# A change to a kernel

A Trainium2 kernel in raw Bass. Each change is traced through the code before it is run; then its result is given, and at the end why.

## The inputs

From the reference program:

~~~python
kernel_name = 'mk_adj_resnorm_d4_adj_r2_c87d3d'
~~~

The reference program's inputs, by name, type and shape:

~~~text
x: float32 [128, 64, 384]
adj: float32 [128, 64, 64]
L0_gnn_Wq: float32 [384, 384]
L0_gnn_Wk: float32 [384, 384]
L0_gnn_Wv: float32 [384, 384]
L0_gnn_bv: float32 [384]
L0_gnn_Wo: float32 [384, 384]
L0_gnn_bo: float32 [384]
L1_gnn_Wq: float32 [384, 384]
L1_gnn_bq: float32 [384]
L1_gnn_Wk: float32 [384, 384]
L1_gnn_bk: float32 [384]
L1_gnn_Wv: float32 [384, 384]
L1_gnn_bv: float32 [384]
L1_gnn_beta: float32 []
L2_gnn_Wl: float32 [2, 384, 384]
L2_gnn_bl: float32 [2, 384]
L2_gnn_Ws: float32 [2, 384, 384]
L2_gnn_bs: float32 [2, 384]
L2_gnn_Wr: float32 [2, 384, 384]
L2_gnn_br: float32 [2, 384]
L2_gnn_ln_w: float32 [2, 384]
L2_gnn_ln_b: float32 [2, 384]
L3_gnn_Wq: float32 [384, 384]
L3_gnn_Wk: float32 [384, 384]
L3_gnn_Wv: float32 [384, 384]
L3_gnn_bv: float32 [384]
L3_gnn_Wo: float32 [384, 384]
L3_gnn_bo: float32 [384]
~~~

## The kernel

This version passes the check below. Parts that the changes do not touch are left out, as marked.

~~~python
from contextlib import ExitStack
import concourse.bass as bass
from concourse import mybir
F32 = mybir.dt.float32
F32R = mybir.dt.float32r
ALU = mybir.AluOpType
ACT = mybir.ActivationFunctionType
AX = mybir.AxisListType
P = 128
NODES = 64
D = 384
KT = D // P
HEADS = 12
PAIRS = HEADS // 2
GPU = P // NODES
UNITS = 4
ROWS = P * UNITS
LN_EPS = 1e-5
LN_EPS_INNER = 1e-12
MASKED = -9000000000000000.0
SPLIT = ((0, 0), (1, 0), (0, 1))
def counted(value):
    return not isinstance(value, int) or value > 0
def inside(index, count):
    return not isinstance(index, int) or 0 <= index < count
def over_groups(eng, groups, group):
    pairs = groups // 2
    for par in range(2):
        group(par, 0, par)
    with eng.Fori(1, pairs - 1) as pair:
        for par in range(2):
            group(pair * 2 + par, pair, par)
    for par in range(2):
        group(groups - 2 + par, pairs - 1, par)
class Shared:
    def __init__(self, nc, ctx, first_mats):
        def sb(name, shape, dt=F32):
            return ctx.enter_context(nc.sbuf_tensor(name, shape, dt))
        self.ones = sb("ones", [P, P])
        self.ident = sb("ident", [P, P])
        self.pick = sb("pick", [P, P], F32R)
        self.mhalf = sb("mhalf", [P, 1])
        self.epst = sb("epst", [P, 1])
        self.epsi = sb("epsi", [P, 1])
        self.v2 = [sb(f"v2{b}", [P, UNITS * GPU, PAIRS, 64]) for b in range(2)]
        self.k4 = [sb(f"k4{b}", [P, GPU, KT, 4, NODES]) for b in range(2)]
        self.raw = [sb(f"raw{m}", [P, KT, D]) for m in range(4)]
        self.s_raw = [nc.alloc_semaphore(f"s_raw{m}") for m in range(4)]
        self.loads = [0] * 4
        c_const = nc.alloc_semaphore("c_const")
        c_zero = nc.alloc_semaphore("c_zero")
        c_pick = nc.alloc_semaphore("c_pick")
        with nc.Block() as block:
            @block.sync
            def _(sp):
                self.load(sp, first_mats)
            @block.gpsimd
            def _(pool):
                nc.gpsimd.memset(self.ones[:, :], 1.0).then_inc(c_const, 1)
                nc.gpsimd.memset(self.mhalf[:, :], -0.5).then_inc(c_const, 1)
                nc.gpsimd.memset(self.epst[:, :], LN_EPS).then_inc(c_const, 1)
                nc.gpsimd.memset(self.epsi[:, :], LN_EPS_INNER).then_inc(c_const, 1)
                pool.wait_ge(c_const, 4)
                nc.gpsimd.affine_select(out=self.ident[:, :], in_=self.ones[:, :], compare_op=ALU.is_equal, fill=0.0,
                                        base=0, pattern=[[-1, P]], channel_multiplier=1).then_inc(c_const, 1)
                for b in range(2):
                    nc.gpsimd.memset(self.k4[b][:, :, :, :, :], 0.0).then_inc(c_zero, 1)
            @block.vector
            def _(dve):
                nc.vector.memset(self.pick[:, :].bitcast(F32), 0.0).then_inc(c_pick, 1)
                dve.wait_ge(c_pick, 1)
                dve.wait_ge(c_const, 4)
                for row in (0, 32):
                    nc.vector.tensor_copy(self.pick[row:row + 1, :], self.ones[row:row + 1, :]).then_inc(c_const, 1)
                for b in range(2):
                    nc.vector.memset(self.v2[b][:, :, :, :], 0.0).then_inc(c_zero, 1)
    def load(self, sp, mats, free=None):
        for m, mat in enumerate(mats):
# ... lines 79 to 82 left out
class Pass:
    def __init__(self, nc, ctx, tag):
        self.nc, self.ctx, self.tag, self.sems = nc, ctx, tag, []
    def sb(self, name, shape, dt=F32):
        return self.ctx.enter_context(self.nc.sbuf_tensor(f"{self.tag}_{name}", shape, dt))
    def ps(self, name, shape):
        return self.ctx.enter_context(self.nc.psum_tensor(f"{self.tag}_{name}", shape, F32))
    def sem(self, name):
        self.sems.append(self.nc.alloc_semaphore(f"{self.tag}_{name}"))
        return self.sems[-1]
def attention_pass(nc, tag, src, dst, adj, weights, scale, transposed, wo, bv, bo, beta, edge_factor, groups,
                   shared, next_mats):
    units = groups * UNITS
    mats, row_bias_cols = weights
    NM = len(mats)
# ... lines 98 to 100 left out
    dst_u = dst.rearrange("(i u p) d -> i u p d", u=UNITS, p=P)
    with ExitStack() as ctx:
        a = Pass(nc, ctx, tag)
        W = [a.sb(f"w{m}", [P, 2, KT, D], F32R) for m in range(NM)]
        ident, raw, s_raw = shared.ident, shared.raw, shared.s_raw
        mhalf, epst = shared.mhalf, shared.epst
        loaded = [16 * n for n in shared.loads]
        bvs = a.sb("bvs", [P, PAIRS, 64])
        bos = a.sb("bos", [P, D])
        qkb = a.sb("qkb", [P, 2, KT])
        betas = a.sb("betas", [P, 1])
        xa = a.sb("xa", [P, UNITS, D])
        xT = [a.sb(f"xT{b}", [P, 2, KT, ROWS], F32R) for b in range(2)]
        edge = [a.sb(f"edge{b}", [P, UNITS, NODES]) for b in range(2)]
        off = a.sb("off", [P, UNITS, NODES])
        sbias = [a.sb(f"sbias{b}", [P, UNITS, NODES]) for b in range(2)]
        qT = [a.sb(f"qT{b}", [P, KT, ROWS]) for b in range(2)]
        kT = [a.sb(f"kT{b}", [P, KT, ROWS]) for b in range(2)]
        v2, k4 = shared.v2, shared.k4
        sc = [a.sb(f"sc{b}", [P, HEADS, NODES]) for b in range(2)]
        pr = [a.sb(f"pr{b}", [P, HEADS, NODES]) for b in range(2)]
        st = [a.sb(f"st{b}", [P, 6, HEADS]) for b in range(2)]
        pT = [a.sb(f"pT{b}", [P, PAIRS, P]) for b in range(2)]
        oT = [a.sb(f"oT{b}", [P, 2, KT, P], F32R if wo else F32) for b in range(2)]
        xr = [a.sb(f"xr{b}", [P, D]) for b in range(2)]
        res = [a.sb(f"res{b}", [P, D]) for b in range(2)]
        ln = [a.sb(f"ln{b}", [P, 10]) for b in range(2)]
        yo = [a.sb(f"yo{b}", [P, D]) for b in range(2)]
        ps_s = a.ps("ps_s", [P, 2 * 512])
        ps_t = a.ps("ps_t", [P, 2 * 512])
        ps_o = a.ps("ps_o", [P, 512])
        ps_y = a.ps("ps_y", [P, 512])
        ps_p = [a.ps(f"ps_p{b}", [P, 512]) for b in range(2)]
        ps_w = [*ps_p, ps_o, ps_y]
        s_small = a.sem("s_small")
        c_zero = a.sem("c_zero")
        pe_w, act_w, dve_w = a.sem("pe_w"), a.sem("act_w"), a.sem("dve_w")
        s_xa = a.sem("s_xa")
        s_edge = [a.sem(f"s_edge{b}") for b in range(2)]
        s_xr = [a.sem(f"s_xr{b}") for b in range(2)]
        s_out = [a.sem(f"s_out{b}") for b in range(2)]
        pe_x, pe_p, pe_s, pe_t, pe_o, pe_y = (a.sem(x) for x in ("pe_x", "pe_p", "pe_s", "pe_t", "pe_o", "pe_y"))
        act_x, act_qk, act_v, act_e, act_pT, act_o = (
            a.sem(x) for x in ("act_x", "act_qk", "act_v", "act_e", "act_pT", "act_o"))
        dve_x, dve_off, dve_bias, dve_k4, dve_sc, dve_mx, dve_mn, dve_sum, dve_inv, dve_o = (
            a.sem(x) for x in ("dve_x", "dve_off", "dve_bias", "dve_k4", "dve_sc", "dve_mx", "dve_mn",
                               "dve_sum", "dve_inv", "dve_o"))
        dve_m0, dve_rinv, dve_res, dve_bn, dve_mv, dve_y = (
            a.sem(x) for x in ("dve_m0", "dve_rinv", "dve_res", "dve_bn", "dve_mv", "dve_y"))
        pool_sub, pool_p, pool_ve, pool_rs, pool_v, pool_xr = (
            a.sem(x) for x in ("pool_sub", "pool_p", "pool_ve", "pool_rs", "pool_v", "pool_xr"))
        n_small = 2 + (bo is not None) + (2 if row_bias_cols else 0) + (beta is not None)
        steps = NM * KT
        AHEAD = (("q", 0), ("x", 0), ("q", 1), ("q", 2), ("x", 1), ("k", 0), ("k", 1), ("k", 2), ("x", 2),
                 ("v", 0), ("v", 1), ("v", 2), ("v", 3))
        BETWEEN = (((), (0,), (1, 2)), ((), (3,), (4, 5)), ((6,), (7,), (8, 9)), ((10,), (11,), (12,)))
        def exists(i, pos):
            return inside(i + (2 if AHEAD[pos][0] == "x" else 1), groups)
        def bank_of(par, pos):
            return ps_p[(par + pos) % 2]
# ... lines 161 to 169 left out
        def _(sp):
            sp.dma_start(xa[:, :, :], src_g[0]).then_inc(s_xa, 16)
            sp.wait_ge(c_zero, 1)
            for odd in range(2):
                heads = bv.rearrange("(a h o d) -> a h o d", a=1, o=2, d=32)[:, :, odd, :]
                sp.dma_start(bvs[64 * odd:64 * odd + 64, :, 32 * odd:32 * odd + 32],
                             heads.to_broadcast([64, PAIRS, 32])).then_inc(s_small, 16)
            if bo is not None:
                sp.dma_start(bos[:, :], bo.rearrange("(a d) -> a d", a=1).to_broadcast([P, D])).then_inc(s_small, 16)
            for j, b in enumerate(row_bias_cols or ()):
                sp.dma_start(qkb[:, j, :], b.rearrange("(t p) -> p t", p=P),
                             allow_slow_non_contiguous=True).then_inc(s_small, 16)
            if beta is not None:
                sp.dma_start(betas[:, :], beta.to_broadcast([P, 1])).then_inc(s_small, 16)
            sp.dma_start(edge[0][:, :, :], adj_g[0]).then_inc(s_edge[0], 16)
            sp.wait_ge(pe_x, KT)
            sp.dma_start(xa[:, :, :], src_g[1]).then_inc(s_xa, 16)
            shared.load(sp, next_mats, lambda m: sp.wait_ge(dve_w, KT * min(m + 1, NM)))
            def store(n, i, s):
                if inside(n, units):
                    sp.wait_ge(dve_y, n + 1)
                    sp.dma_start(dst_u[i, s], yo[s % 2][:, :]).then_inc(s_out[s % 2], 16)
            def group(i, pair, par):
                for s in range(UNITS):
                    n = i * UNITS + s
                    if s == 0 and inside(i + 1, groups):
                        if counted((i - 1) * UNITS + UNITS):
                            sp.wait_ge(dve_sc, (i - 1) * UNITS + UNITS)
                        sp.dma_start(edge[1 - par][:, :, :], adj_g[i + 1]).then_inc(s_edge[1 - par], 16)
                    if s == 0 and inside(i + 2, groups):
                        sp.wait_ge(pe_x, KT * (i + 2))
                        sp.dma_start(xa[:, :, :], src_g[i + 2]).then_inc(s_xa, 16)
                    if counted(n - 1):
                        sp.wait_ge(dve_res, n - 1)
                    sp.dma_start(xr[s % 2][:, :], src_u[i, s]).then_inc(s_xr[s % 2], 16)
                    if s >= 2:
                        store(n - 2, i, s - 2)
                    else:
                        store(n - 2, i - 1, s + 2)
            over_groups(sp, groups, group)
            store(units - 2, groups - 1, 2)
            store(units - 1, groups - 1, 3)
            for b in range(2):
                sp.wait_ge(s_out[b], 16 * (units // 2))
        @block.gpsimd
        def _(pool):
            def rstd(n, b):
                if inside(n, units):
                    pool.wait_ge(dve_mv, n + 1)
                    nc.gpsimd.tensor_tensor(ln[b][:, 8:9], ln[b][:, 7:8], epst[:, :], ALU.add).then_inc(pool_ve, 1)
                    pool.wait_ge(pool_ve, n + 1)
                    nc.gpsimd.tensor_tensor(ln[b][:, 9:10], ln[b][:, 8:9], mhalf[:, :], ALU.pow).then_inc(pool_rs, 1)
            def value_bias(n, par, s):
                pool.wait_ge(act_v, n + 1)
                got = v2[par][:, GPU * s:GPU * s + GPU, :, :]
                nc.gpsimd.tensor_tensor(got, got, bvs[:, :, :].unsqueeze(1).to_broadcast([P, GPU, PAIRS, 64]),
                                        ALU.add).then_inc(pool_v, 1)
            def output_bias(n, count, b):
                if not inside(n, units) or bo is None:
                    return
                pool.wait_ge(s_xr[b], 16 * (count + 1))
                nc.gpsimd.tensor_tensor(xr[b][:, :], xr[b][:, :], bos[:, :], ALU.add).then_inc(pool_xr, 1)
            pool.wait_ge(s_small, 16 * n_small)
            def group(i, pair, par):
                for s in range(UNITS):
                    n, b = i * UNITS + s, s % 2
                    rstd(n - 2, b)
                    pool.wait_ge(dve_mx, n + 1)
                    if counted(2 * (n - 1)):
                        pool.wait_ge(pe_t, 2 * (n - 1))
                    nc.gpsimd.tensor_tensor(pr[b][:, :, :], sc[b][:, :, :],
                                            st[b][:, 0, :].unsqueeze(2).to_broadcast([P, HEADS, NODES]),
                                            ALU.subtract).then_inc(pool_sub, 1)
                    value_bias(n, par, s)
                    output_bias(n - 1, pair * 4 + 2 * par + (s - 1) // 2, (s - 1) % 2)
                    pool.wait_ge(dve_rinv, n + 1)
                    nc.gpsimd.tensor_tensor(pr[b][:, :, :], pr[b][:, :, :],
                                            st[b][:, 5, :].unsqueeze(2).to_broadcast([P, HEADS, NODES]),
                                            ALU.mult).then_inc(pool_p, 1)
            over_groups(pool, groups, group)
            output_bias(units - 1, units // 2 - 1, 1)
            rstd(units - 2, 0)
            rstd(units - 1, 1)
        @block.tensor
        def _(pe):
            if transposed:
                for m in range(NM):
                    pe.wait_ge(s_raw[m], loaded[m])
                    for t in range(KT):
# ... lines 259 to 261 left out
                        for o in range(KT):
                            last = nc.tensor.transpose(ps_w[step % 4][:, o * P:(o + 1) * P],
                                                       raw[m][:, o, t * P:(t + 1) * P], ident[:, :])
                        last.then_inc(pe_w, 1)
            def rows_T(g, t, bank):
                for u in range(UNITS):
                    last = nc.tensor.transpose(bank[:, u * P:(u + 1) * P], xa[:, u, t * P:(t + 1) * P], ident[:, :])
                last.then_inc(pe_x, 1)
            def ahead(i, par, pos):
                if not exists(i, pos):
# ... lines 272 to 274 left out
                if kind == "x":
                    if counted(KT * (at + 2) + o + 1):
                        pe.wait_ge(dve_x, KT * (at + 2) + o + 1)
                elif kind == "v":
                    if counted(UNITS * (at + 1) + o + 1):
                        pe.wait_ge(act_v, UNITS * (at + 1) + o + 1)
                else:
                    if counted(6 * (at + 1) + (3 if kind == "k" else 0) + o + 1):
                        pe.wait_ge(act_qk, 6 * (at + 1) + (3 if kind == "k" else 0) + o + 1)
                kind, o = AHEAD[pos]
                if kind == "x":
# ... lines 286 to 288 left out
                pe.wait_ge(act_x, KT * (i + 2))
                pe.wait_ge(dve_x, KT * (i + 2))
                rows = xT[1 - par]
                if kind == "v":
                    for c, (l, r) in enumerate(SPLIT):
                        for t in range(KT):
                            last = nc.tensor.matmul(bank[:, :D], rows[:, l, t, o * P:(o + 1) * P], W[2][:, r, t, :],
                                                    start=c + t == 0, stop=c == 2 and t == KT - 1)
                else:
                    m = "qk".index(kind)
                    for c, (l, r) in enumerate(SPLIT):
                        for t in range(KT):
                            last = nc.tensor.matmul(bank[:, :], W[m][:, l, t, o * P:(o + 1) * P], rows[:, r, t, :],
                                                    start=c + t == 0, stop=c == 2 and t == KT - 1)
                last.then_inc(pe_p, 1)
            def scores(n, par, s):
                if not inside(n, units):
                    return
                pe.wait_ge(dve_k4, n + 1)
                if counted(n):
                    pe.wait_ge(dve_sc, n)
                for t in range(KT):
                    for g in range(GPU):
                        c = s * P + g * NODES
                        last = nc.tensor.matmul(ps_s[g * NODES:(g + 1) * NODES, t * 256:(t + 1) * 256],
                                                qT[par][:, t, c:c + NODES], k4[s % 2][:, g, t, :, :],
                                                start=True, stop=True)
                last.then_inc(pe_s, 1)
            def probs_T(n, b):
                if not inside(n, units):
                    return
                pe.wait_ge(pool_p, n + 1)
                for h in range(PAIRS):
                    if h in (0, 4):
                        if counted(2 * n - 1 + (h == 4)):
                            pe.wait_ge(act_pT, 2 * n - 1 + (h == 4))
                    last = nc.tensor.transpose(ps_t[:, h * P:(h + 1) * P], pr[b][:, 2 * h:2 * h + 2, :], ident[:, :])
                    if h in (3, 5):
                        last.then_inc(pe_t, 1)
            def values(n, par, s):
                if not inside(n, units):
                    return
                pe.wait_ge(act_pT, 2 * (n + 1))
                pe.wait_ge(pool_v, n + 1)
                if counted(n):
                    pe.wait_ge(act_o, n)
                if wo:
                    if counted(n):
                        pe.wait_ge(dve_o, n)
                for h in range(PAIRS):
                    for g in range(GPU):
                        r = 64 * (h % 2)
                        last = nc.tensor.matmul(ps_o[r:r + 64, (h // 2) * P + g * NODES:(h // 2) * P + (g + 1) * NODES],
                                                v2[par][:, GPU * s + g, h, :], pT[s % 2][:, h, g * NODES:(g + 1) * NODES],
                                                start=True, stop=True)
                last.then_inc(pe_o, 1)
            def output(n, b):
                if not inside(n, units):
                    return
                pe.wait_ge(act_o, n + 1)
                if counted(n):
                    pe.wait_ge(dve_res, n)
                if wo:
                    pe.wait_ge(dve_o, n + 1)
                    for c, (l, r) in enumerate(SPLIT):
                        for t in range(KT):
                            last = nc.tensor.matmul(ps_y[:, :D], oT[b][:, l, t, :], W[3][:, r, t, :],
                                                    start=c + t == 0, stop=c == 2 and t == KT - 1)
                else:
                    for t in range(KT):
                        last = nc.tensor.transpose(ps_y[:, t * P:(t + 1) * P], oT[b][:, 0, t, :], ident[:, :])
                last.then_inc(pe_y, 1)
            pe.wait_ge(s_xa, 16)
            pe.wait_ge(dve_w, steps)
            for t in range(KT):
                if t == 2:
                    pe.wait_ge(dve_x, 1)
                rows_T(0, t, bank_of(1, t - 3))
            for pos in range(len(AHEAD)):
                ahead(-1, 1, pos)
            def fill(i, par, s, c):
                for pos in BETWEEN[s][c]:
                    ahead(i, par, pos)
            def group(i, pair, par):
                for s in range(UNITS):
                    n = i * UNITS + s
                    ppar, ps = (par, s - 1) if s else (1 - par, UNITS - 1)
                    scores(n, par, s)
                    fill(i, par, s, 0)
                    probs_T(n - 1, ps % 2)
                    fill(i, par, s, 1)
                    values(n - 1, ppar, ps)
                    fill(i, par, s, 2)
                    output(n - 1, ps % 2)
            over_groups(pe, groups, group)
            probs_T(units - 1, 1)
            values(units - 1, 1, UNITS - 1)
            output(units - 1, 1)
        @block.scalar
        def _(act):
            for step in range(steps):
                m, t = divmod(step, KT)
                if transposed:
                    act.wait_ge(pe_w, step + 1)
                    nc.scalar.activation(W[m][:, 0, t, :], ps_w[step % 4][:, :D], ACT.Copy).then_inc(act_w, 1)
                else:
                    act.wait_ge(s_raw[m], loaded[m])
                    nc.scalar.activation(W[m][:, 0, t, :], raw[m][:, t, :], ACT.Copy).then_inc(act_w, 1)
            if row_bias_cols:
                act.wait_ge(s_small, 16 * n_small)
            def rows_T(g, gpar, t, bank):
                act.wait_ge(pe_x, KT * g + t + 1)
                nc.scalar.activation(xT[gpar][:, 0, t, :], bank[:, :], ACT.Copy).then_inc(act_x, 1)
            def taken(g, gpar, idx, bank):
                act.wait_ge(pe_p, 10 * g + idx + 1)
                if idx < 6:
                    m, o = divmod(idx, 3)
                    if inside(g - 2, groups):
                        if counted(UNITS * (g - 1)):
                            act.wait_ge(pe_s, UNITS * (g - 1))
                        if counted(UNITS * (g - 1)):
                            act.wait_ge(dve_k4, UNITS * (g - 1))
                    out = (qT, kT)[m][gpar][:, o, :]
                    if row_bias_cols:
                        i = nc.scalar.activation(out, bank[:, :], ACT.Identity, bias=qkb[:, m, o:o + 1])
                    else:
                        i = nc.scalar.activation(out, bank[:, :], ACT.Copy)
                    i.then_inc(act_qk, 1)
                else:
                    u = idx - 6
                    if counted(UNITS * (g - 2) + u + 1):
                        act.wait_ge(pe_o, UNITS * (g - 2) + u + 1)
                    for g2 in range(GPU):
                        for odd in range(2):
                            got = bank[g2 * NODES:(g2 + 1) * NODES, :D].rearrange("p (h o d) -> p h o d", o=2, d=32)
                            i = nc.scalar.activation(v2[gpar][64 * odd:64 * odd + 64, GPU * u + g2, :, 32 * odd:32 * odd + 32],
# ... lines 425 to 433 left out
            def fill(i, par, s, c):
                for pos in BETWEEN[s][c]:
                    ahead(i, par, pos)
# ... lines 437 to 440 left out
            def probs_T(n, b):
                if not inside(n, units):
                    return
                for half, (lo, hi) in enumerate(((0, 4), (4, 6))):
                    act.wait_ge(pe_t, 2 * n + half + 1)
                    if counted(n - 1):
                        act.wait_ge(pe_o, n - 1)
                    nc.scalar.activation(pT[b][:, lo:hi, :], ps_t[:, lo * P:hi * P].rearrange("p (h q) -> p h q", q=P),
                                         ACT.Copy).then_inc(act_pT, 1)
            def exp(n, b):
                act.wait_ge(pool_sub, n + 1)
                nc.scalar.activation(pr[b][:, :, :], pr[b][:, :, :], ACT.Exp).then_inc(act_e, 1)
            def values(n, b):
                if not inside(n, units):
                    return
                act.wait_ge(pe_o, n + 1)
                if counted(n - 1):
                    act.wait_ge(pe_y, n - 1)
                if wo:
                    if counted(n - 1):
                        act.wait_ge(dve_o, n - 1)
                nc.scalar.activation(oT[b][:, 0, :, :], ps_o[:, :D].rearrange("p (t q) -> p t q", q=P),
                                     ACT.Copy).then_inc(act_o, 1)
            def group(i, pair, par):
                for s in range(UNITS):
# ... lines 466 to 485 left out
        def _(dve):
            nc.vector.memset(bvs[:, :, :], 0.0).then_inc(c_zero, 1)
            for step in range(steps):
                m, t = divmod(step, KT)
                dve.wait_ge(act_w, step + 1)
                got = ps_w[step % 4][:, :D] if transposed else raw[m][:, t, :]
                nc.vector.tensor_tensor(W[m][:, 1, t, :], got, W[m][:, 0, t, :].bitcast(F32),
                                        ALU.subtract).then_inc(dve_w, 1)
            def rows_T(g, gpar, t, bank):
                dve.wait_ge(act_x, KT * g + t + 1)
                nc.vector.tensor_tensor(xT[gpar][:, 1, t, :], bank[:, :], xT[gpar][:, 0, t, :].bitcast(F32),
                                        ALU.subtract).then_inc(dve_x, 1)
            def fill(i, par, s):
                for chunk in BETWEEN[s]:
                    for pos in chunk:
                        kind, t = AHEAD[pos]
                        if kind == "x" and exists(i, pos):
                            rows_T(i + 2, par, t, bank_of(par, pos))
            def edges(g, pair, gpar):
                if not inside(g, groups):
                    return
                dve.wait_ge(s_edge[gpar], 16 * (pair + 1))
                if beta is not None:
                    dve.wait_ge(dve_bias, g)
                    nc.vector.tensor_scalar(off[:, :, :], edge[gpar][:, :, :], 0.0, MASKED, ALU.is_le, ALU.mult).then_inc(dve_off, 1)
                    dve.wait_ge(dve_off, g + 1)
                    nc.vector.scalar_tensor_tensor(out=sbias[gpar][:, :, :], in0=edge[gpar][:, :, :], scalar=betas[:, 0:1],
                                                   in1=off[:, :, :], op0=ALU.mult, op1=ALU.add).then_inc(dve_bias, 1)
                else:
                    nc.vector.tensor_scalar(sbias[gpar][:, :, :], edge[gpar][:, :, :], edge_factor, 0.0, ALU.mult, ALU.add).then_inc(dve_bias, 1)
            def spread(n, i, par, s):
                if not inside(n, units):
                    return
                dve.wait_ge(act_qk, 6 * (i + 1))
                if counted(n - 1):
                    dve.wait_ge(pe_s, n - 1)
                for j in range(4):
                    q = slice(32 * j, 32 * j + 32)
                    got = kT[par][q, :, s * P:(s + 1) * P].rearrange("p t (g k) -> p g t k", g=GPU)
                    last = nc.vector.tensor_copy(k4[s % 2][q, :, :, j, :], got)
                last.then_inc(dve_k4, 1)
            def softmax_max(n, par, s):
                b = s % 2
                dve.wait_ge(pe_s, n + 1)
                dve.wait_ge(dve_bias, ni[0] + 1)
                if counted(n - 1):
                    dve.wait_ge(pool_sub, n - 1)
                nc.vector.scalar_tensor_tensor(
                    out=sc[b][:, :, :], in0=ps_s[:, :HEADS * NODES].rearrange("p (h k) -> p h k", k=NODES), scalar=scale,
                    in1=sbias[par][:, s, :].unsqueeze(1).to_broadcast([P, HEADS, NODES]), op0=ALU.mult, op1=ALU.add,
                ).then_inc(dve_sc, 1)
                dve.wait_ge(dve_sc, n + 1)
                if counted(n - 1):
                    dve.wait_ge(pool_p, n - 1)
                nc.vector.tensor_reduce(st[b][:, 0, :], sc[b][:, :, :], AX.X, ALU.max).then_inc(dve_mx, 1)
                if wo:
                    nc.vector.tensor_reduce(st[b][:, 1, :], sc[b][:, :, :], AX.X, ALU.min).then_inc(dve_mn, 1)
            def softmax_sum(n, s):
                b = s % 2
                dve.wait_ge(act_e, n + 1)
                nc.vector.tensor_reduce(st[b][:, 2, :], pr[b][:, :, :], AX.X, ALU.add).then_inc(dve_sum, 1)
                if wo:
                    dve.wait_ge(dve_mn, n + 1)
                    dve.wait_ge(dve_mx, n + 1)
                    nc.vector.scalar_tensor_tensor(out=st[b][:, 3, :], in0=st[b][:, 1, :], scalar=-1.0, in1=st[b][:, 0, :],
                                                   op0=ALU.mult, op1=ALU.max).then_inc(dve_m0, 1)
                    dve.wait_ge(dve_sum, n + 1)
                    nc.vector.reciprocal(st[b][:, 4, :], st[b][:, 2, :]).then_inc(dve_inv, 1)
                    dve.wait_ge(dve_inv, n + 1)
                    dve.wait_ge(dve_m0, n + 1)
                    nc.vector.scalar_tensor_tensor(out=st[b][:, 5, :], in0=st[b][:, 3, :], scalar=0.0, in1=st[b][:, 4, :],
                                                   op0=ALU.not_equal, op1=ALU.mult).then_inc(dve_rinv, 1)
                else:
                    dve.wait_ge(dve_sum, n + 1)
                    nc.vector.reciprocal(st[b][:, 5, :], st[b][:, 2, :]).then_inc(dve_rinv, 1)
            def low_part(n, b):
                if not inside(n, units) or not wo:
                    return
                dve.wait_ge(act_o, n + 1)
                nc.vector.tensor_tensor(oT[b][:, 1, :, :], ps_o[:, :D].rearrange("p (t q) -> p t q", q=P),
                                        oT[b][:, 0, :, :].bitcast(F32), ALU.subtract).then_inc(dve_o, 1)
            def residual(n, count, b):
                if not inside(n, units):
                    return
                dve.wait_ge(pe_y, n + 1)
                if bo is None:
                    dve.wait_ge(s_xr[b], 16 * (count + 1))
                else:
                    dve.wait_ge(pool_xr, n + 1)
                nc.vector.tensor_tensor(res[b][:, :], ps_y[:, :D], xr[b][:, :], ALU.add).then_inc(dve_res, 1)
                dve.wait_ge(dve_res, n + 1)
                nc.vector.bn_stats(ln[b][:, 0:6], res[b][:, :]).then_inc(dve_bn, 1)
                dve.wait_ge(s_small, 16)
                dve.wait_ge(dve_bn, n + 1)
                nc.vector.bn_aggr(ln[b][:, 6:8], ln[b][:, 0:6]).then_inc(dve_mv, 1)
            def normed(n, count, b):
                if not inside(n, units):
                    return
                dve.wait_ge(pool_rs, n + 1)
                dve.wait_ge(dve_mv, n + 1)
                if counted(16 * count):
                    dve.wait_ge(s_out[b], 16 * count)
                nc.vector.tensor_scalar(yo[b][:, :], res[b][:, :], ln[b][:, 6:7], ln[b][:, 9:10], ALU.subtract,
                                        ALU.mult).then_inc(dve_y, 1)
            if row_bias_cols or beta is not None:
                dve.wait_ge(s_small, 16 * n_small)
            for t in range(KT):
                rows_T(0, 0, t, bank_of(1, t - 3))
            edges(0, 0, 0)
            fill(-1, 1, 0)
            fill(-1, 1, 1)
            fill(-1, 1, 2)
            spread(0, 0, 0, 0)
            fill(-1, 1, 3)
            ni = [0]
            def group(i, pair, par):
                ni[0] = i
                for s in range(UNITS):
                    n = i * UNITS + s
                    count = pair * 4 + 2 * par + s // 2 - 1
                    residual(n - 2, count, s % 2)
                    softmax_max(n, par, s)
                    normed(n - 2, count, s % 2)
                    if s < UNITS - 1:
                        spread(n + 1, i, par, s + 1)
                    else:
                        spread(n + 1, i + 1, 1 - par, 0)
                    if s == 2:
                        edges(i + 1, pair + (1 if par else 0), 1 - par)
                    low_part(n - 1, (s - 1) % 2)
                    softmax_sum(n, s)
                    fill(i, par, s)
            over_groups(dve, groups, group)
            low_part(units - 1, 1)
            for n in (units - 2, units - 1):
                residual(n, n // 2, n % 2)
# ... lines 622 to 624 left out
def digcn_pass(nc, tag, src, dst, adj, mats, row_biases, ln_scale, ln_shift, residual_src, groups, shared,
               next_mats):
    units = groups * UNITS
    LEFT, RIGHT, SELF = range(3)
# ... lines 629 to 634 left out
    with ExitStack() as ctx:
        a = Pass(nc, ctx, tag)
        W = [a.sb(f"w{m}", [P, 2, KT, D], F32R) for m in range(3)]
# ... lines 638 to 642 left out
        bias = a.sb("bias", [P, 3, D], F32R)
        gain = a.sb("gain", [P, D])
        shift = a.sb("shift", [P, D])
        after = a.sb("after", [P, P])
        before = a.sb("before", [P, P])
# ... lines 648 to 682 left out
        s_small, s_xa, c_zero, c_row, c_mask = (a.sem(x) for x in ("s_small", "s_xa", "c_zero", "c_row", "c_mask"))
# ... lines 684 to 687 left out
        dve_x, dve_h, dve_u, dve_mx, dve_sum, dve_inv, dve_dsum, dve_deps, dve_rs, dve_attn, dve_wide, dve_dg, dve_part = (
            a.sem(x) for x in ("dve_x", "dve_h", "dve_u", "dve_mx", "dve_sum", "dve_inv", "dve_dsum", "dve_deps",
                               "dve_rs", "dve_attn", "dve_wide", "dve_dg", "dve_part"))
        dve_c, dve_bn, dve_mv, dve_g, dve_o, dve_r, dve_bn2, dve_mv2, dve_y = (
            a.sem(x) for x in ("dve_c", "dve_bn", "dve_mv", "dve_g", "dve_o", "dve_r", "dve_bn2", "dve_mv2", "dve_y"))
# ... lines 693 to 702 left out
        def _(sp):
            sp.dma_start(xa[:, :, :], src_g[0]).then_inc(s_xa, 16)
            sp.dma_start(edge[0][:, :, :], adj_g[0]).then_inc(s_edge[0], 16)
            for j, b in enumerate(row_biases):
                for row in (0, 32):
                    sp.dma_start(brow[row:row + 1, j, :], b).then_inc(s_small, 16)
            sp.dma_start(gain[:, :], ln_scale.to_broadcast([P, D])).then_inc(s_small, 16)
            sp.dma_start(shift[:, :], ln_shift.to_broadcast([P, D])).then_inc(s_small, 16)
            sp.wait_ge(pe_x, KT)
            sp.dma_start(xa[:, :, :], src_g[1]).then_inc(s_xa, 16)
            shared.load(sp, next_mats, lambda m: sp.wait_ge(dve_w, KT * min(m + 1, 3)))
            def store(n, i, s):
                if inside(n, units):
                    sp.wait_ge(dve_y if ends else act_y, n + 1)
                    sp.dma_start(dst_u[i, s], yo[s % 2][:, :]).then_inc(s_out[s % 2], 16)
            def group(i, pair, par):
                for s in range(UNITS):
                    n = i * UNITS + s
                    if s == 1 and inside(i + 1, groups):
                        if counted(i):
                            sp.wait_ge(pool_d, i)
                        sp.dma_start(edge[1 - par][:, :, :], adj_g[i + 1]).then_inc(s_edge[1 - par], 16)
                    if s == 1 and inside(i + 2, groups):
                        sp.wait_ge(pe_x, KT * (i + 2))
                        sp.dma_start(xa[:, :, :], src_g[i + 2]).then_inc(s_xa, 16)
                    if ends:
                        if counted(n - 1):
                            sp.wait_ge(dve_r, n - 1)
                        sp.dma_start(xr[s % 2][:, :], res_u[i, s]).then_inc(s_xr[s % 2], 16)
                    if s >= 2:
                        store(n - 2, i, s - 2)
                    else:
                        store(n - 2, i - 1, s + 2)
            over_groups(sp, groups, group)
            store(units - 2, groups - 1, 2)
            store(units - 1, groups - 1, 3)
            for b in range(2):
                sp.wait_ge(s_out[b], 16 * (units // 2))
        @block.gpsimd
        def _(pool):
            nc.gpsimd.affine_select(out=after[:, :], in_=ones[:, :], compare_op=ALU.is_gt, fill=0.0,
                                    base=0, pattern=[[-1, P]], channel_multiplier=1).then_inc(c_mask, 1)
            nc.gpsimd.affine_select(out=before[:, :], in_=ones[:, :], compare_op=ALU.is_gt, fill=0.0,
                                    base=0, pattern=[[1, P]], channel_multiplier=-1).then_inc(c_mask, 1)
            nc.gpsimd.tensor_tensor(same[:, :], ident[:, 0:NODES], ident[:, NODES:P], ALU.add).then_inc(c_mask, 1)
            def attention(g, gpar, step):
                if not inside(g, groups):
                    return
                if step == 0:
                    pool.wait_ge(dve_mx, g + 1)
                    nc.gpsimd.tensor_tensor(u1[:, :, :], u0[:, :, :], st[:, 0, :].unsqueeze(2).to_broadcast([P, UNITS, NODES]),
                                            ALU.subtract).then_inc(pool_sub, 1)
                elif step == 1:
                    pool.wait_ge(dve_inv, g + 1)
                    nc.gpsimd.tensor_tensor(u3[:, :, :], u2[:, :, :], st[:, 2, :].unsqueeze(2).to_broadcast([P, UNITS, NODES]),
                                            ALU.mult).then_inc(pool_p, 1)
                    pool.wait_ge(pool_p, g + 1)
                    pool.wait_ge(s_edge[gpar], 16 * (gpair(g, gpar) + 1))
                    nc.gpsimd.tensor_tensor(u4[:, :, :], u3[:, :, :], edge[gpar][:, :, :], ALU.mult).then_inc(pool_d, 1)
                elif step == 2:
                    pool.wait_ge(dve_attn, g + 1)
                    pool.wait_ge(c_mask, masks)
                    nc.gpsimd.tensor_tensor(u6[:, :, :], u5[:, :, :], same[:, :].unsqueeze(1).to_broadcast([P, UNITS, NODES]),
                                            ALU.mult).then_inc(pool_pick, 1)
                else:
                    for m in range(2):
                        pool.wait_ge(act_a, 2 * g + m + 1)
                        nc.gpsimd.tensor_tensor(aT[gpar][:, m, 1, :, :], part[m][:, :, :],
                                                aT[gpar][:, m, 0, :, :].bitcast(F32), ALU.subtract).then_inc(pool_a, 1)
            def gpair(g, gpar):
                return g // 2 if isinstance(g, int) else pi[0] + (1 if gpar == 0 else 0)
            pi = [0]
            def rstd(n, b, eps, at, ready, ve, rs):
                if inside(n, units):
                    pool.wait_ge(ready, n + 1)
                    nc.gpsimd.tensor_tensor(ln[b][:, at + 2:at + 3], ln[b][:, at + 1:at + 2], eps[:, :], ALU.add).then_inc(ve, 1)
                    pool.wait_ge(ve, n + 1)
                    nc.gpsimd.tensor_tensor(ln[b][:, at + 3:at + 4], ln[b][:, at + 2:at + 3], mhalf[:, :], ALU.pow).then_inc(rs, 1)
            for step in range(4):
                attention(0, 0, step)
            def group(i, pair, par):
                pi[0] = pair
                for s in range(UNITS):
                    n = i * UNITS + s
                    if ends:
                        rstd(n - 2, s % 2, epst, 16, dve_mv2, pool_ve2, pool_rs2)
                    rstd(n - 1, (s - 1) % 2, epsi, 6, dve_mv, pool_ve, pool_rs)
                    for step in ((), (0,), (1, 2), (3,))[s]:
                        attention(i + 1, 1 - par, step)
            over_groups(pool, groups, group)
            rstd(units - 1, 1, epsi, 6, dve_mv, pool_ve, pool_rs)
            if ends:
                rstd(units - 2, 0, epst, 16, dve_mv2, pool_ve2, pool_rs2)
                rstd(units - 1, 1, epst, 16, dve_mv2, pool_ve2, pool_rs2)
# ... lines 797 to 808 left out
            def rows_T(g, tiles=range(KT)):
                if not inside(g, groups):
                    return
                pe.wait_ge(s_xa, 16 * (g + 1))
                for t in tiles:
                    if counted(KT * g + t):
                        pe.wait_ge(dve_x, KT * g + t)
                    for u in range(UNITS):
                        last = nc.tensor.transpose(ps_x[:, u * P:(u + 1) * P], xa[:, u, t * P:(t + 1) * P], ident[:, :])
                    last.then_inc(pe_x, 1)
# ... lines 819 to 909 left out
            def rows_T(g, gpar, tiles=range(KT)):
                if not inside(g, groups):
                    return
                for t in tiles:
                    act.wait_ge(pe_x, KT * g + t + 1)
                    nc.scalar.activation(hT[gpar][:, 0, t, :], ps_x[:, :], ACT.Copy).then_inc(act_x, 1)
# ... lines 916 to 986 left out
            def rows_T(g, gpar, tiles=range(KT)):
                if not inside(g, groups):
                    return
                for t in tiles:
                    dve.wait_ge(act_x, KT * g + t + 1)
                    nc.vector.tensor_tensor(hT[gpar][:, 1, t, :], ps_x[:, :], hT[gpar][:, 0, t, :].bitcast(F32),
                                            ALU.subtract).then_inc(dve_x, 1)
# ... lines 994 to 1074 left out
            def normed(n, count, b):
                if not inside(n, units) or not ends:
                    return
                dve.wait_ge(pool_rs2, n + 1)
                if counted(16 * count):
                    dve.wait_ge(s_out[b], 16 * count)
                nc.vector.tensor_scalar(yo[b][:, :], c3[b][:, :], ln[b][:, 16:17], ln[b][:, 19:20], ALU.subtract,
                                        ALU.mult).then_inc(dve_y, 1)
# ... lines 1083 to 1113 left out
def graph_layers(nc, ins, out):
    def flat(name):
        return ins[name].rearrange("b n d -> (b n) d")
    x, adj = flat("x"), flat("adj")
    groups = x.shape[0] // ROWS
    kept = [nc.dram_tensor(f"rows{k}", (x.shape[0], D), F32, kind="Internal").ap() for k in range(4)]
# ... lines 1120 to 1126 left out
    shared = Shared(nc, ctx, w0)
# ... lines 1128 to 1139 left out
_INS = (["x", "adj"] + [f"L0_gnn_{k}" for k in ("Wq", "Wk", "Wv", "bv", "Wo", "bo")]
# ... lines 1141 to 1143 left out
def kernel(**inputs):
# ... lines 1145 to 1149 left out
    for name in _INS:
# ... lines 1151 to 1154 left out
        ins[name] = nc.dram_tensor(f"in_{name}", a.shape, mybir.dt.from_np(a.dtype), kind="ExternalInput").ap()
    out = nc.dram_tensor("out", tuple(inputs["x"].shape), F32, kind="ExternalOutput").ap()
# ... lines 1157 to 1159 left out
~~~

## The check

Each version is built for the chip and then run in the instruction-level simulator with its race detector on. The run must end, and the outputs must be finite and agree with the reference within bounds. A version can fail by a data race, a semaphore race, a deadlock, NaN or inf, wrong values, a read of memory that it has not written, or a refusal by the build. The simulator fills memory that was never written with NaN and refuses most reads of bytes that still belong to an earlier tile.

## Change 1, to the kernel above

~~~diff
--- before.py
+++ after.py
@@ -17,6 +17,7 @@
 ROWS = P * UNITS
 LN_EPS = 1e-5
 LN_EPS_INNER = 1e-12
+HEAD_STEP = 84
 MASKED = -9000000000000000.0
 SPLIT = ((0, 0), (1, 0), (0, 1))
 def counted(value):
@@ -43,13 +44,14 @@
         self.epst = sb("epst", [P, 1])
         self.epsi = sb("epsi", [P, 1])
         self.v2 = [sb(f"v2{b}", [P, UNITS * GPU, PAIRS, 64]) for b in range(2)]
-        self.k4 = [sb(f"k4{b}", [P, GPU, KT, 4, NODES]) for b in range(2)]
+        self.even_odd = sb("even_odd", [P, 2])
         self.raw = [sb(f"raw{m}", [P, KT, D]) for m in range(4)]
         self.s_raw = [nc.alloc_semaphore(f"s_raw{m}") for m in range(4)]
         self.loads = [0] * 4
         c_const = nc.alloc_semaphore("c_const")
         c_zero = nc.alloc_semaphore("c_zero")
         c_pick = nc.alloc_semaphore("c_pick")
+        c_heads = nc.alloc_semaphore("c_heads")
         with nc.Block() as block:
             @block.sync
             def _(sp):
@@ -63,8 +65,10 @@
                 pool.wait_ge(c_const, 4)
                 nc.gpsimd.affine_select(out=self.ident[:, :], in_=self.ones[:, :], compare_op=ALU.is_equal, fill=0.0,
                                         base=0, pattern=[[-1, P]], channel_multiplier=1).then_inc(c_const, 1)
-                for b in range(2):
-                    nc.gpsimd.memset(self.k4[b][:, :, :, :, :], 0.0).then_inc(c_zero, 1)
+                nc.gpsimd.memset(self.even_odd[:, :], 0.0).then_inc(c_zero, 1)
+                pool.wait_ge(c_zero, 1)
+                for head in range(4):
+                    nc.gpsimd.memset(self.even_odd[32 * head:32 * head + 32, head % 2:head % 2 + 1], 1.0).then_inc(c_heads, 1)
             @block.vector
             def _(dve):
                 nc.vector.memset(self.pick[:, :].bitcast(F32), 0.0).then_inc(c_pick, 1)
@@ -107,7 +111,6 @@
         loaded = [16 * n for n in shared.loads]
         bvs = a.sb("bvs", [P, PAIRS, 64])
         bos = a.sb("bos", [P, D])
-        qkb = a.sb("qkb", [P, 2, KT])
         betas = a.sb("betas", [P, 1])
         xa = a.sb("xa", [P, UNITS, D])
         xT = [a.sb(f"xT{b}", [P, 2, KT, ROWS], F32R) for b in range(2)]
@@ -115,8 +118,10 @@
         off = a.sb("off", [P, UNITS, NODES])
         sbias = [a.sb(f"sbias{b}", [P, UNITS, NODES]) for b in range(2)]
         qT = [a.sb(f"qT{b}", [P, KT, ROWS]) for b in range(2)]
-        kT = [a.sb(f"kT{b}", [P, KT, ROWS]) for b in range(2)]
-        v2, k4 = shared.v2, shared.k4
+        k2 = [a.sb(f"k2{b}", [P, KT, 2, ROWS]) for b in range(2)]
+        v2, even_odd = shared.v2, shared.even_odd
+        qkb = a.sb("qkb", [P, 2, KT])
+        kbm = a.sb("kbm", [P, 2, KT])
         sc = [a.sb(f"sc{b}", [P, HEADS, NODES]) for b in range(2)]
         pr = [a.sb(f"pr{b}", [P, HEADS, NODES]) for b in range(2)]
         st = [a.sb(f"st{b}", [P, 6, HEADS]) for b in range(2)]
@@ -127,6 +132,7 @@
         ln = [a.sb(f"ln{b}", [P, 10]) for b in range(2)]
         yo = [a.sb(f"yo{b}", [P, D]) for b in range(2)]
         ps_s = a.ps("ps_s", [P, 2 * 512])
+        logits = ps_s[:, 8:8 + HEADS * HEAD_STEP].rearrange("p (h x) -> p h x", x=HEAD_STEP)
         ps_t = a.ps("ps_t", [P, 2 * 512])
         ps_o = a.ps("ps_o", [P, 512])
         ps_y = a.ps("ps_y", [P, 512])
@@ -142,8 +148,8 @@
         pe_x, pe_p, pe_s, pe_t, pe_o, pe_y = (a.sem(x) for x in ("pe_x", "pe_p", "pe_s", "pe_t", "pe_o", "pe_y"))
         act_x, act_qk, act_v, act_e, act_pT, act_o = (
             a.sem(x) for x in ("act_x", "act_qk", "act_v", "act_e", "act_pT", "act_o"))
-        dve_x, dve_off, dve_bias, dve_k4, dve_sc, dve_mx, dve_mn, dve_sum, dve_inv, dve_o = (
-            a.sem(x) for x in ("dve_x", "dve_off", "dve_bias", "dve_k4", "dve_sc", "dve_mx", "dve_mn",
+        dve_x, dve_off, dve_bias, dve_kb, dve_sc, dve_mx, dve_mn, dve_sum, dve_inv, dve_o = (
+            a.sem(x) for x in ("dve_x", "dve_off", "dve_bias", "dve_kb", "dve_sc", "dve_mx", "dve_mn",
                                "dve_sum", "dve_inv", "dve_o"))
         dve_m0, dve_rinv, dve_res, dve_bn, dve_mv, dve_y = (
             a.sem(x) for x in ("dve_m0", "dve_rinv", "dve_res", "dve_bn", "dve_mv", "dve_y"))
@@ -301,18 +307,22 @@
                             last = nc.tensor.matmul(bank[:, :], W[m][:, l, t, o * P:(o + 1) * P], rows[:, r, t, :],
                                                     start=c + t == 0, stop=c == 2 and t == KT - 1)
                 last.then_inc(pe_p, 1)
-            def scores(n, par, s):
+            def scores_may(n, i, s):
                 if not inside(n, units):
                     return
-                pe.wait_ge(dve_k4, n + 1)
+                if s == 0:
+                    pe.wait_ge(act_qk, 6 * (i + 1))
                 if counted(n):
                     pe.wait_ge(dve_sc, n)
+            def scores(n, par, s):
                 for t in range(KT):
                     for g in range(GPU):
-                        c = s * P + g * NODES
-                        last = nc.tensor.matmul(ps_s[g * NODES:(g + 1) * NODES, t * 256:(t + 1) * 256],
-                                                qT[par][:, t, c:c + NODES], k4[s % 2][:, g, t, :, :],
-                                                start=True, stop=True)
+                        for r in range(2):
+                            c, q = s * P + g * NODES, slice(64 * r, 64 * r + 64)
+                            h = PAIRS * r + 2 * t
+                            last = nc.tensor.matmul(logits[g * NODES:(g + 1) * NODES, h:h + 2, :NODES],
+                                                    qT[par][q, t, c:c + NODES], k2[par][q, t, :, c:c + NODES],
+                                                    start=True, stop=True)
                 last.then_inc(pe_s, 1)
             def probs_T(n, b):
                 if not inside(n, units):
@@ -335,12 +345,13 @@
                 if wo:
                     if counted(n):
                         pe.wait_ge(dve_o, n)
-                for h in range(PAIRS):
-                    for g in range(GPU):
-                        r = 64 * (h % 2)
-                        last = nc.tensor.matmul(ps_o[r:r + 64, (h // 2) * P + g * NODES:(h // 2) * P + (g + 1) * NODES],
-                                                v2[par][:, GPU * s + g, h, :], pT[s % 2][:, h, g * NODES:(g + 1) * NODES],
-                                                start=True, stop=True)
+                for t in range(KT):
+                    for r in range(2):
+                        for g in range(GPU):
+                            last = nc.tensor.matmul(ps_o[64 * r:64 * r + 64, t * P + g * NODES:t * P + (g + 1) * NODES],
+                                                    v2[par][:, GPU * s + g, 2 * t + r, :],
+                                                    pT[s % 2][:, KT * r + t, g * NODES:(g + 1) * NODES],
+                                                    start=True, stop=True)
                 last.then_inc(pe_o, 1)
             def output(n, b):
                 if not inside(n, units):
@@ -379,7 +390,12 @@
                     fill(i, par, s, 1)
                     values(n - 1, ppar, ps)
                     fill(i, par, s, 2)
+                    if s < UNITS - 1:
+                        scores_may(n + 1, i, s + 1)
+                    else:
+                        scores_may(n + 1, i + 1, 0)
                     output(n - 1, ps % 2)
+            scores_may(0, 0, 0)
             over_groups(pe, groups, group)
             probs_T(units - 1, 1)
             values(units - 1, 1, UNITS - 1)
@@ -396,6 +412,7 @@
                     nc.scalar.activation(W[m][:, 0, t, :], raw[m][:, t, :], ACT.Copy).then_inc(act_w, 1)
             if row_bias_cols:
                 act.wait_ge(s_small, 16 * n_small)
+                act.wait_ge(dve_kb, 2)
             def rows_T(g, gpar, t, bank):
                 act.wait_ge(pe_x, KT * g + t + 1)
                 nc.scalar.activation(xT[gpar][:, 0, t, :], bank[:, :], ACT.Copy).then_inc(act_x, 1)
@@ -406,13 +423,19 @@
                     if inside(g - 2, groups):
                         if counted(UNITS * (g - 1)):
                             act.wait_ge(pe_s, UNITS * (g - 1))
-                        if counted(UNITS * (g - 1)):
-                            act.wait_ge(dve_k4, UNITS * (g - 1))
-                    out = (qT, kT)[m][gpar][:, o, :]
-                    if row_bias_cols:
-                        i = nc.scalar.activation(out, bank[:, :], ACT.Identity, bias=qkb[:, m, o:o + 1])
+                    if m == 0:
+                        if row_bias_cols:
+                            i = nc.scalar.activation(qT[gpar][:, o, :], bank[:, :], ACT.Identity, bias=qkb[:, 0, o:o + 1])
+                        else:
+                            i = nc.scalar.activation(qT[gpar][:, o, :], bank[:, :], ACT.Copy)
                     else:
-                        i = nc.scalar.activation(out, bank[:, :], ACT.Copy)
+                        for j in range(2):
+                            if row_bias_cols:
+                                i = nc.scalar.activation(k2[gpar][:, o, j, :], bank[:, :], ACT.Identity,
+                                                         bias=kbm[:, j, o:o + 1], scale=even_odd[:, j:j + 1])
+                            else:
+                                i = nc.scalar.activation(k2[gpar][:, o, j, :], bank[:, :], ACT.Copy,
+                                                         scale=even_odd[:, j:j + 1])
                     i.then_inc(act_qk, 1)
                 else:
                     u = idx - 6
@@ -513,17 +536,6 @@
                                                    in1=off[:, :, :], op0=ALU.mult, op1=ALU.add).then_inc(dve_bias, 1)
                 else:
                     nc.vector.tensor_scalar(sbias[gpar][:, :, :], edge[gpar][:, :, :], edge_factor, 0.0, ALU.mult, ALU.add).then_inc(dve_bias, 1)
-            def spread(n, i, par, s):
-                if not inside(n, units):
-                    return
-                dve.wait_ge(act_qk, 6 * (i + 1))
-                if counted(n - 1):
-                    dve.wait_ge(pe_s, n - 1)
-                for j in range(4):
-                    q = slice(32 * j, 32 * j + 32)
-                    got = kT[par][q, :, s * P:(s + 1) * P].rearrange("p t (g k) -> p g t k", g=GPU)
-                    last = nc.vector.tensor_copy(k4[s % 2][q, :, :, j, :], got)
-                last.then_inc(dve_k4, 1)
             def softmax_max(n, par, s):
                 b = s % 2
                 dve.wait_ge(pe_s, n + 1)
@@ -531,7 +543,7 @@
                 if counted(n - 1):
                     dve.wait_ge(pool_sub, n - 1)
                 nc.vector.scalar_tensor_tensor(
-                    out=sc[b][:, :, :], in0=ps_s[:, :HEADS * NODES].rearrange("p (h k) -> p h k", k=NODES), scalar=scale,
+                    out=sc[b][:, :, :], in0=logits[:, :, :NODES], scalar=scale,
                     in1=sbias[par][:, s, :].unsqueeze(1).to_broadcast([P, HEADS, NODES]), op0=ALU.mult, op1=ALU.add,
                 ).then_inc(dve_sc, 1)
                 dve.wait_ge(dve_sc, n + 1)
@@ -589,13 +601,15 @@
                                         ALU.mult).then_inc(dve_y, 1)
             if row_bias_cols or beta is not None:
                 dve.wait_ge(s_small, 16 * n_small)
+            if row_bias_cols:
+                for j in range(2):
+                    nc.vector.tensor_scalar(kbm[:, j, :], qkb[:, 1, :], even_odd[:, j:j + 1], 0.0, ALU.mult, ALU.add).then_inc(dve_kb, 1)
             for t in range(KT):
                 rows_T(0, 0, t, bank_of(1, t - 3))
             edges(0, 0, 0)
             fill(-1, 1, 0)
             fill(-1, 1, 1)
             fill(-1, 1, 2)
-            spread(0, 0, 0, 0)
             fill(-1, 1, 3)
             ni = [0]
             def group(i, pair, par):
@@ -606,10 +620,6 @@
                     residual(n - 2, count, s % 2)
                     softmax_max(n, par, s)
                     normed(n - 2, count, s % 2)
-                    if s < UNITS - 1:
-                        spread(n + 1, i, par, s + 1)
-                    else:
-                        spread(n + 1, i + 1, 1 - par, 0)
                     if s == 2:
                         edges(i + 1, pair + (1 if par else 0), 1 - par)
                     low_part(n - 1, (s - 1) % 2)
~~~

### Trace

1. Hunks in order.
 - `HEAD_STEP = 84`, a new constant.
 - `Shared`: `k4` removed; `even_odd` [128, 2] and semaphore `c_heads` added.
 - `Shared`, GpSimd: two `k4` memsets removed; one zero memset of `even_odd` with `.then_inc(c_zero, 1)`, a `pool.wait_ge(c_zero, 1)`, and four memsets of 1.0 on 32-partition blocks (`c_heads`).
 - Pass: `kT` replaced by `k2` [128, 3, 2, 512]; `qkb` moved; `kbm` added; `logits` view of `ps_s`; `dve_k4` replaced by `dve_kb`.
 - TensorE: `scores` split into `scores_may` (waits) and `scores` (64-row matmuls); `values` reindexed; `scores_may` called ahead of `output`.
 - ScalarE: wait on `dve_kb`; the k projection is written twice with masks; the `dve_k4` wait is removed.
 - VectorE: `spread` and its calls removed; `softmax_max` reads `logits`; `kbm` computed.

2. `logits` geometry. Head slot h starts at column 8 + 84h. Slot 5 covers 428 to 491, slot 6 starts at 512, slot 11 covers 932 to 995. The view ends at 1016 of 1024. Slots 0 to 5 lie in the first bank and 6 to 11 in the second, and no pair h:h+2 with h = 0, 2, 4, 6, 8, 10 crosses 512. Each matmul writes 2 × 64 columns inside one bank.

3. Do two row tiles meet in one bank? `h = PAIRS * r + 2 * t`: r = 0 (partitions 0 to 63) gives slots 0 to 5, first bank; r = 1 gives slots 6 to 11, second bank. The Trainium skill's PSUM page makes writes from different row tiles of one tiling mode into one bank and quadrant at the same time an error; this layout separates them. The two g values are different column tiles, output partitions 0 and 64. All matmuls have `start=True, stop=True`, so clearing the bits of a bank loses no partial sum.

4. Head arithmetic. Rows 64r to 64r+63 of tile t hold real heads 4t+2r and 4t+2r+1. `even_odd[32*head.., head % 2]` is 1.0, so `k2[..., j, :]` keeps only the head of parity j, and the contraction gives head 4t+2r+j in slot 6r+2t+j. `probs_T` transposes slot pairs, so pair 3r+t is real pair 2t+r. `values` uses `2 * t + r` for `v2` and `KT * r + t` for `pT`, output rows 64r and column block t. The old form with h = 2t+r gave the same place. Values agree.

5. k bias. `kbm[:, j, :]` = `qkb[:, 1, :]` times the mask, and the activation gives mask*k + mask*b. `kbm` is computed after the `s_small` wait; ScalarE waits `dve_kb` at 2, and both VectorE increments come after its weight loop, which needs only `act_w` steps ScalarE issues earlier. No cycle. The scale and bias operands are [P, 1] pointers, which the ScalarE page allows.

6. `k2` reuse. ScalarE writes group g into `k2[g % 2]` after `pe_s >= 4(g-1)`, which covers the last score of group g-2 (unit 4(g-1)-1). The dropped `dve_k4` wait guarded only `spread`'s reads of `kT`, which are gone. `act_qk` rises on the second k write; ScalarE's queue is strict FIFO, and the same bank is read by both, so the bank is released after the second.

7. Does `scores_may` deadlock? At unit n it waits `dve_sc >= n+1` before `output(n-1)`. VectorE's `softmax_max(n)` comes after `residual(n-2)`, needing `pe_y >= n-1`, which is `output(n-2)` in the previous PE trip; and needs `pe_s >= n+1`, issued at the head of trip n. First trip: `scores_may(0, 0, 0)` waits `act_qk >= 6`, after the prologue projections. At s = 3 it waits `act_qk >= 6(i+2)`; the last k position, 7, is issued at s = 2. Last trip: n+1 equals `units`, so `inside` returns. ScalarE's `ahead` and `group` are partly left out. The printed lines show no cycle.

8. Space. Per partition, `k4` and `kT` release 12288 + 12288 bytes; `k2` takes 2 × 3 × 2 × 512 × 4 = 24576. Only `even_odd` and `kbm`, about 32 bytes, are growth.

9. The zeroing of `even_odd`. Who can raise `c_zero` in `Shared`? GpSimd: `nc.gpsimd.memset(self.even_odd[:, :], 0.0).then_inc(c_zero, 1)`. VectorE, unchanged: `nc.vector.memset(self.v2[b][:, :, :, :], 0.0).then_inc(c_zero, 1)`, twice. The total is 3, and the new wait is `pool.wait_ge(c_zero, 1)`.

10. Is VectorE's increment ordered after that wait? Its stream waits `c_pick >= 1` and `c_const >= 4`, makes two copies, then issues the `v2` memsets. The four `c_const` increments come from GpSimd memsets issued before the `affine_select` and before the `even_odd` memset. Nothing in VectorE's stream waits on `c_zero` or on anything after it in the GpSimd stream. So a `v2` memset may finish first and make `c_zero` 1 while the zero memset is in flight; the wait would then pass without proving anything.

11. Does timing or another line close it? A `v2` memset covers 4 × 2 × 6 × 64 = 3072 elements per partition, so GpSimd would usually be first, but that is duration, not order. The older uses differ: in `c_const`, the VectorE copies come after VectorE's own wait for 4, and the `affine_select` after GpSimd's, so no fifth increment can stand in for one of the first four. Before the change, no printed line waited on this `c_zero`, so its two sources were harmless. The change removed the `k4` memsets and turned the shared counter into a gate.

12. Would the data also be at risk? If the wait passed early, the 1.0 memsets would follow the zero memset into the same bytes with no completion established; each 32-partition block stays with the same Q7 cores, so values may still come out right. The fault is first one of the semaphore: the value 1 can come from either engine.

13. Ranking. Geometry, head order, reuse of `k2`, progress and space close on printed lines. The unclosed place is `pool.wait_ge(c_zero, 1)`, met in the set-up block before any pass and present on every schedule, since the VectorE increments are never ordered with it. The forecast is a semaphore race on `c_zero`.

Verdict before the run: it fails with a semaphore race (chance of passing: 9 in 100).

### Result

The version failed with a semaphore race.

~~~text
SemaphoreRace: Pool (I-66) waits for semaphore $105 c_zero >= 1, which can be met by Pool (I-64) (incremented it to 1) and also by DVE (I-77) (incremented it to 2), DVE (I-78) (incremented it to 3): on hardware the wait may pass after either.
~~~

## Trying a fix

Step 10 found it: Pool I-64 is the zero memset, I-66 waits for `c_zero >= 1`, and DVE I-77 and I-78 are the two `v2` memsets, unordered with it. A count that only Pool raises will do for the wait here; `c_heads` is one.

~~~diff
--- before.py
+++ after.py
@@ -66,6 +66,6 @@
                 nc.gpsimd.affine_select(out=self.ident[:, :], in_=self.ones[:, :], compare_op=ALU.is_equal, fill=0.0,
                                         base=0, pattern=[[-1, P]], channel_multiplier=1).then_inc(c_const, 1)
-                nc.gpsimd.memset(self.even_odd[:, :], 0.0).then_inc(c_zero, 1)
-                pool.wait_ge(c_zero, 1)
+                nc.gpsimd.memset(self.even_odd[:, :], 0.0).then_inc(c_heads, 1)
+                pool.wait_ge(c_heads, 1)
                 for head in range(4):
                     nc.gpsimd.memset(self.even_odd[32 * head:32 * head + 32, head % 2:head % 2 + 1], 1.0).then_inc(c_heads, 1)
~~~

In the printed lines only Pool raises `c_heads`: once for the zero memset, then four times after the wait, so no other increment can stand in for the first. The total becomes 5 and nothing printed waits on it; `c_zero` keeps two increments and no printed waiter. No space is added and no cycle. The remaining risk is a second fault in the passes, in the `k2` reuse or the moved waits, which the set-up race hid; their printed counts agree. Chance of passing: 85 in 100.

The patched version passed the check.

The pass confirms that the first wait can now be met by the zero memset alone, and that no second fault shows under the check; the patched version was not run on a chip. The patch cures the fault. It gives up no overlap and no part of the change, since the wait itself was already there. No printed line calls for the same mend: `c_zero` in `Shared` keeps two VectorE increments and no printed waiter.

## Why change 1 failed

With increments of 1 each, as on `c_zero`, a wait for at least a count proves an event only if every increment that it did not count is ordered after the wait, or after the increments that it counted. The two VectorE increments are ordered after neither; the message names both as able to meet the wait. Before the change no printed line waited on this counter.

A chip is exposed too (not run). The memset of 1.0 at partition 32 uses cores counted from its own start, different from those that zero those rows. The Trainium skill's GPSIMD page says that consecutive Pool instructions are no barrier between cores, and asks for a semaphore wait where one reads what a different core wrote; a second write to those rows needs the same order. A late zero could erase a 1.0 and spoil the key mask.

The trace in hindsight. The forecast was right; steps 9 and 10 decided it. Step 12 is false: "each 32-partition block stays with the same Q7 cores". Cores count from the operand's start, so partitions 32 to 63 are zeroed by cores 2 and 3 but set to 1.0 by cores 0 and 1; only the block at 0 agrees. An early pass therefore puts the data at risk. The numbers of steps 2, 8 and 11 recount: slots 428 to 491, 512 and 932 to 995, view end 1016, 24576 bytes, 3072 elements. Step 7 rests partly on left-out `ahead` and `group` lines; the patched version's pass settles its doubt about a cycle under the check.

To carry over. When a change adds the first wait on an existing semaphore, list every increment of it and check that each one the wait does not count is ordered after the wait, or after the increments that it counts. For GpSimd writes over the same rows with no wait proved between them, count the cores from each operand's start partition before saying that values may still come out right.
